# A change to a kernel

A Trainium2 kernel in raw Bass. Each change is traced through the code before it is run; then its result is given, and at the end why.

## The inputs

From the reference program:

~~~python
kernel_name = 'mk_macaron_d1_jaxref_r8_043eac'
_drawn_inputs = setup_inputs
def setup_inputs(seed: int=0):
    np.random.seed(seed)
    _w = jnp.asarray
    def _L0_attn_setup():
        import jax, jax.numpy as jnp
        import numpy as np
        from jax import lax
        N_EMBD = 128
        N_HEAD = 16
        HEAD_DIM = N_EMBD // N_HEAD
        EPS = 1e-06
        B, T = (4, 256)
        def _feature_map(x):
            return jax.nn.elu(x) + 1.0
        key = jax.random.key(seed)
        ks = jax.random.split(key, 5)
        scale = 1.0 / np.sqrt(N_EMBD)
        return {'x': jax.random.normal(ks[0], (B, T, N_EMBD), jnp.float32), 'W_attn': jax.random.normal(ks[1], (N_EMBD, 3 * N_EMBD), jnp.float32) * scale, 'b_attn': jax.random.normal(ks[2], (3 * N_EMBD,), jnp.float32) * 0.01, 'W_proj': jax.random.normal(ks[3], (N_EMBD, N_EMBD), jnp.float32) * scale, 'b_proj': jax.random.normal(ks[4], (N_EMBD,), jnp.float32) * 0.01}
    _L0_attn_in = _L0_attn_setup()
    def _L0_ffn_setup():
        import jax, jax.numpy as jnp
        import numpy as np
        B, S = (4, 64)
        H = 128
        I = 352
        E = 8
        K = 2
        IS = 176
        key = jax.random.key(seed)
        ks = jax.random.split(key, 8)
        def init(k, shape, fan_in):
            return (jax.random.normal(k, shape, jnp.float32) / np.sqrt(fan_in)).astype(jnp.float32)
        return {'hidden_states': jax.random.normal(ks[0], (B, S, H), jnp.float32), 'gate_w': init(ks[1], (H, E), H), 'Wg': init(ks[2], (E, H, I), H), 'Wu': init(ks[3], (E, H, I), H), 'Wd': init(ks[4], (E, I, H), I), 'Sg': init(ks[5], (H, IS), H), 'Su': init(ks[6], (H, IS), H), 'Sd': init(ks[7], (IS, H), IS)}
    _L0_ffn_in = _L0_ffn_setup()
    _d = {'L0_attn_x': _L0_attn_in['x'], 'L0_attn_W_attn': _L0_attn_in['W_attn'], 'L0_attn_b_attn': _L0_attn_in['b_attn'], 'L0_attn_W_proj': _L0_attn_in['W_proj'], 'L0_attn_b_proj': _L0_attn_in['b_proj'], 'L0_ffn_gate_w': _L0_ffn_in['gate_w'], 'L0_ffn_Wg': _L0_ffn_in['Wg'], 'L0_ffn_Wu': _L0_ffn_in['Wu'], 'L0_ffn_Wd': _L0_ffn_in['Wd'], 'L0_ffn_Sg': _L0_ffn_in['Sg'], 'L0_ffn_Su': _L0_ffn_in['Su'], 'L0_ffn_Sd': _L0_ffn_in['Sd']}
    _x0 = _d['L0_attn_x']
    _d['L0_attn_x'] = jax.random.normal(jax.random.fold_in(jax.random.key(seed), 1), (32, 256, 128), dtype=_x0.dtype)
    del _x0
    return _d
def setup_inputs(seed=0):
    import zlib
    import numpy as np
    out = dict(_drawn_inputs(seed))
    spreads = {}
    factors = {'L0_attn_b_attn': 3.526, 'L0_attn_b_proj': 3.795}
    for name, (base, spread) in spreads.items():
        noise = np.random.default_rng([zlib.crc32(name.encode()), seed]).standard_normal(out[name].shape)
        drawn = base * np.exp(spread * noise) if base else spread * noise
        out[name] = jnp.asarray(drawn.astype(out[name].dtype))
    for name, factor in factors.items():
        out[name] = (out[name] * factor).astype(out[name].dtype)
    return out
~~~

## The kernel

This version passes the check below. Parts that the changes do not touch are left out, as marked.

~~~python
import math
from contextlib import ExitStack
import concourse.bass as bass
from concourse import mybir
F32, F16, I32, U32 = mybir.dt.float32, mybir.dt.float16, mybir.dt.int32, mybir.dt.uint32
ALU = mybir.AluOpType
ACT = mybir.ActivationFunctionType
AX = mybir.AxisListType
P = 128
D = 128
E = 8
K = 2
FI = 352
FS = 176
B, S = 32, 256
T = B * S
TILE = P
NJ = 4
GT = NJ * TILE
NG = T // GT
HEADS, HD = 16, 8
BLK = 256
HALVES = BLK // P
NBLK = T * K // BLK + E
# ... lines 25 to 33 left out
SX, SWT, SH, SY, SBIAS = 10, 8, 2, 4, 10
# ... lines 35 to 39 left out
VD = HD + 1
KVW = HEADS * HD * VD
PHASES = 5
LAST = 4
MERGED = 12
COMPLETE = 10
XE = 4
ROWS_AHEAD = 4
def macaron(nc, x, w_attn, b_attn, w_proj, b_proj, gate_w, wg, wu, wd, sg, su, sd, out):
    ctx = ExitStack()
    with ctx:
        def sb(name, shape, dt=F32):
            return ctx.enter_context(nc.sbuf_tensor(name, shape, dt))
        def ps(name, shape, dt=F32):
            return ctx.enter_context(nc.psum_tensor(name, shape, dt))
        def sem(name):
            return ctx.enter_context(nc.semaphore(name))
# ... lines 57 to 59 left out
        PR = sb("PR", [P, NG * NJ * K])
# ... lines 61 to 69 left out
        WSIZE = E * NC * D
        space = sb("space", [P, 3 * WSIZE])
        expert_w = [space[:, w * WSIZE:(w + 1) * WSIZE] for w in range(3)]
        taken = [0]
        def reused(pattern, **sizes):
            n, at = 1, taken[0]
            for size in sizes.values():
                n *= size
            taken[0] += n
            return space[:, at:at + n].rearrange(pattern, **sizes)
# ... lines 80 to 90 left out
        before = sb("before", [P, P], F16)
# ... lines 92 to 111 left out
        which = sb("which", [P, NJ, E], U32)
# ... lines 113 to 130 left out
        past = sb("past", [P, NBLK], F16)
        eb = sb("eb", [P, NBLK])
        rowf = sb("rowf", [P, NBLK])
        block_row = sb("block_row", [P, NBLK])
        row_i = sb("row_i", [P, NBLK], I32)
        exp_i = sb("exp_i", [P, NBLK + 2], I32)
        xe = [sb(f"xe{v}", [P, HALVES, WORDS]) for v in range(XE)]
        eT = [sb(f"eT{u}", [P, 2, BLK], F16) for u in range(2)]
        esil = [sb(f"esil{u}", [P, NC * BLK]) for u in range(2)]
        eh32 = [sb(f"eh32{u}", [P, NC * BLK]) for u in range(2)]
        ehT = [sb(f"ehT{u}", [P, 2, NC, BLK], F16) for u in range(2)]
        ey = [sb(f"ey{u}", [P, HALVES, D]) for u in range(2)]
        places = sb("places", [P, NBLK * HALVES])
# ... lines 144 to 158 stand in the diff
        is_row = sb("is_row", [P, 2])
        ffn = [0]
        PSUM = ps("PSUM", [P, 8 * 512])
        def bank(n, m=1):
            return PSUM[:, 512 * n:512 * (n + m)]
        PT = bank(0).bitcast(F16)
        PL = [bank(1), bank(5)]
# ... lines 166 to 180 left out
        s_small_weights, s_first_tokens, s_tokens = sem("s_small_weights"), sem("s_first_tokens"), sem("s_tokens")
        s_filled, s_constants, s_weights_low, s_weights_high = sem("s_filled"), sem("s_constants"), sem("s_weights_low"), sem("s_weights_high")
        s_expert_weights, s_bias_zeroed = [sem(f"s_expert_weights{w}") for w in range(3)], sem("s_bias_zeroed")
        s_phase = sem("s_phase")
        s_gates_high, s_gates_low = sem("s_gates_high"), sem("s_gates_low")
        s_norm_high, s_norm_low, s_norm_turned, s_xT = sem("s_norm_high"), sem("s_norm_low"), sem("s_norm_turned"), sem("s_xT")
        s_logits, s_chosen, s_positions, s_placed_rows = sem("s_logits"), sem("s_chosen"), sem("s_positions"), sem("s_placed_rows")
        s_margin, s_tanh = sem("s_margin"), sem("s_tanh")
        s_shared_gates, s_shared_ups, s_shared_silu, s_shared_hidden, s_shared_high, s_shared_low, s_shared_out, s_shared_added = (
            sem("s_shared_gates"), sem("s_shared_ups"), sem("s_shared_silu"), sem("s_shared_hidden"), sem("s_shared_high"), sem("s_shared_low"), sem("s_shared_out"), sem("s_shared_added"))
        s_scattered = [sem(f"s_scattered{v}") for v in range(ROWS_AHEAD)]
        s_row_words, s_second_tokens = sem("s_row_words"), sem("s_second_tokens")
        s_row_ends, s_padded, s_tables = sem("s_row_ends"), sem("s_padded"), sem("s_tables")
        s_fresh, s_fresh_turned, s_fresh_T, s_fresh_sums = sem("s_fresh"), sem("s_fresh_turned"), sem("s_fresh_T"), sem("s_fresh_sums")
        s_offsets, s_offsets_turned, s_offsets_T, s_block_sums = (
            sem("s_offsets"), sem("s_offsets_turned"), sem("s_offsets_T"), sem("s_block_sums"))
        s_block_rows = [sem(f"s_block_rows{v}") for v in range(XE)]
        s_block_turned, s_block_T, s_block_products, s_block_silu, s_block_hidden, s_block_high, s_block_low, s_block_out, s_block_results, s_block_places = (
            sem("s_block_turned"), sem("s_block_T"), sem("s_block_products"), sem("s_block_silu"), sem("s_block_hidden"), sem("s_block_high"), sem("s_block_low"),
            sem("s_block_out"), sem("s_block_results"), sem("s_block_places"))
# ... lines 201 to 209 stand in the diff
        s_y, s_y_high, s_y_turned, s_yaT, s_projected, s_attention_added = (
            sem("s_y"), sem("s_y_high"), sem("s_y_turned"), sem("s_yaT"), sem("s_projected"), sem("s_attention_added"))
        s_stored = sem("s_stored")
        def wait(eng, s, v):
            if not isinstance(v, int) or v > 0:
                eng.wait_ge(s, v)
        def phase_end(eng, n):
            eng.drain().then_inc(s_phase, 1)
            eng.wait_ge(s_phase, PHASES * n)
        def pairs(eng, first, last, step, tail=2, head=2):
            for n in range(first, first + head):
                step(n, n % 2)
            with eng.Fori(0, (last - first - head - tail) // 2) as i:
                step(i * 2 + (first + head), 0)
                step(i * 2 + (first + head + 1), 1)
            for n in range(last - tail, last):
                step(n, n % 2)
        def fours(eng, first, last, step):
            for n in range(first, first + XE):
                step(n, n % XE)
            with eng.Fori(0, (last - first - 2 * XE) // XE) as i:
                for v in range(XE):
                    step(i * XE + (first + XE + v), v)
            for n in range(last - XE, last):
                step(n, n % XE)
# ... lines 235 to 265 left out
        def cols(n, width, at=0, size=None):
            return bass.ds(n * width + at, width if size is None else size)
        def X3(n):
            return X[:, cols(n, GT)].rearrange("p (j d) -> p j d", j=NJ)
        block = ctx.enter_context(nc.Block())
        @block.sync
        def _(sp):
            def tokens(ap, g):
                return ap[g * GT:(g + 1) * GT, :].rearrange("(j p) d -> p j d", p=P)
            sp.dma_start(X3(0), tokens(x, 0)).then_inc(s_first_tokens, 16)
            sp.dma_start(X3(1), tokens(x, 1)).then_inc(s_first_tokens, 16)
# ... lines 277 to 287 left out
            for g in range(2, 4):
                sp.dma_start(X3(g), tokens(x, g)).then_inc(s_second_tokens, 16)
            for g in range(4, NG):
                sp.dma_start(X3(g), tokens(x, g)).then_inc(s_tokens, 16)
# ... lines 292 to 299 left out
            def pads(f):
                wait(sp, s_row_ends, f + 1)
# ... lines 302 to 308 left out
            def load_block(f):
                def step(n, v):
                    if isinstance(n, int) and n == (f + 1) * NBLK - 1:
                        sp.wait_ge(s_block_rows[v], (n - v) * (16 // XE))
                        sp.drain().then_inc(s_block_rows[v], 16)
                        return
                    m = n - f * NBLK
                    wait(sp, s_block_T, n - (XE - 1))
                    wait(sp, s_block_places, n - (XE - 1))
                    if isinstance(m, int) and m < XE:
                        at = first_rows[m]
                    else:
                        at = sp.value_load(row_i[0:1, bass.ds(m, 1)], min_val=0, max_val=ROWS - BLK)
                    sp.dma_start(xe[v][:, :, :], routed[bass.ds(at, BLK), :].rearrange("(p h) w -> p h w", p=P)
                                 ).then_inc(s_block_rows[v], 16)
# ... lines 324 to 334 stand in the diff
                             pad_rows[:, :, :]).then_inc(s_padded, 16)
            for f in range(2):
                pads(f)
                sp.wait_ge(s_tables, f + 1)
                first_rows = [sp.value_load(row_i[0:1, m:m + 1], min_val=0, max_val=ROWS - BLK) for m in range(XE)]
# ... lines 340 to 390 stand in the diff
        @block.gpsimd
        def _(pool):
            pool.memset(bias_f[:, :], 0.0)
# ... lines 394 to 404 left out
            pool.memset(exp_i[:, NBLK:NBLK + 2], 0)
# ... lines 406 to 436 left out
            def scatter(n, u):
                pool.wait_ge(s_placed_rows, n + 1)
                pool.wait_ge(s_row_words, n + 1)
                pool.tensor_tensor(ticket[:, u:u + 1], ones32[:, 0:1], ones32[:, 0:1], ALU.mult).then_inc(s_ticket, 1)
# ... lines 441 to 444 left out
            def results(n, u):
                if isinstance(n, int) and n in (NBLK - 1, 2 * NBLK - 1):
                    pool.drain().then_inc(s_carrier, 1)
                    return
                pool.wait_ge(s_block_results, n + 1)
                pool.tensor_tensor(carrier[:, u:u + 1], ones32[:, 0:1], ones32[:, 0:1], ALU.mult).then_inc(s_carrier, 1)
                for h in range(HALVES):
                    pool.indirect_dma_start(result, bass.IndirectOffsetOnAxis(ap=eidx[u][:, h:h + 1], axis=0),
                                            ey[u][:, h, :], None, bounds_check=K * T - 1, oob_is_err=False
                                            ).then_inc(s_results[u], 16)
            def low(n, dst, slot, high, s_high, s_low):
                pool.wait_ge(s_high, n + 1)
                pool.tensor_tensor(dst, xn[:, slot, :, :], high, ALU.subtract).then_inc(s_low, 1)
            def outer(m, q, a):
                pool.wait_ge(s_features, m * 2 + (q + 1))
                k4 = qk[:, q, a, D:2 * D].rearrange("p (h j i) -> p h j i", h=HEADS, j=1).to_broadcast([P, HEADS, VD, HD])
# ... lines 461 to 472 stand in the diff
                ffn[0] = f
                if f == 0:
                    fours(pool, 0, NG, scatter)
                else:
                    def step(m, u, route, attend, ready, settle):
# ... lines 478 to 489 stand in the diff
                            outer(m + 2, 0, 0)
                            outer(m + 2, 0, 1)
                        if settle:
                            scatter(m + (NG - 1), 1 - u)
                    for q in range(2):
                        pool.memset(val[:, q, :, :, HD:VD], 1.0)
                    streams_of(pool, step)
                for v in range(ROWS_AHEAD):
                    pool.wait_ge(s_scattered[v], scattered(f, v))
                phase_end(pool, 2 * f + 1)
# ... lines 500 to 505 stand in the diff
            def part(dst, src):
                return act.activation(dst, src, ACT.Copy, scale=float(2 ** SWT))
            def expert_weights(w, b):
                if not isinstance(w, int):
# ... lines 510 to 513 left out
                for dst, src in weight_parts(w, b):
                    last = part(dst[0], src)
                last.then_inc(s_weights_high, 1)
            def normalize(dst, slot, g):
                xs = X3(g)
                for j in range(NJ):
                    act.activation(dst[:, j, :], xs[:, j, :], ACT.Identity, scale=rstd[:, slot, j:j + 1],
                                   bias=shift[:, slot, j:j + 1])
                act.drain()
            def norm_first(g, v, known):
                act.wait_ge(s_deviations, known)
                wait(act, s_norm_low, g)
                normalize(PXN, v, g)
            def high_first(g, v):
                wait(act, s_scattered[v], (g - v) * (16 * K * NJ // ROWS_AHEAD))
                act.activation(row[v][:, :, 0:D // 2].bitcast(F16), PXN, ACT.Copy).then_inc(s_norm_high, 1)
            def norm(n, u, g):
                act.wait_ge(s_deviations, g + (NG + 3))
                normalize(xn[:, 0, :, :], 0, g)
            def high(n, u, g):
                act.wait_ge(s_scattered[u], (g - u) * (16 * K * NJ // 2) + 16 * K * NJ * NG // ROWS_AHEAD)
                act.activation(row[u][:, :, 0:D // 2].bitcast(F16), xn[:, 0, :, :], ACT.Copy).then_inc(s_norm_high, 1)
            def evacuate(n, u):
                act.wait_ge(s_norm_turned, n + 1)
                act.activation(xT[u][:, :, :], PT[:, :].rearrange("p (a t) -> p a t", a=2), ACT.Copy).then_inc(s_xT, 1)
            def shared_silu(n, c):
                act.wait_ge(s_shared_gates, n * UNITS + (c + 1))
                act.activation(ssil[:, c, :], PS[ffn[0]][c][0][0:SW, :], ACT.Silu,
                               scale=2.0 ** -(SX + SWT)).then_inc(s_shared_silu, 1)
            def shared_high(n):
                act.wait_ge(s_shared_hidden, n * UNITS + UNITS)
                wait(act, s_shared_out, n)
                act.activation(shT[:, 0, :, :], HIDDEN[ffn[0]], ACT.Copy).then_inc(s_shared_high, 1)
            def tanh(n):
                act.wait_ge(s_margin, n + 1)
                act.activation(th[:, :], margin[:, :], ACT.Tanh, scale=0.5 * 2.0 ** -(SX + SWT)).then_inc(s_tanh, 1)
            def words(n, v, g, added=None):
# ... lines 551 to 560 left out
                pr = PR[:, cols(g, NJ * K)].rearrange("p (j k) -> p j k", k=K)
                for k in range(K):
                    last = act.activation(pr[:, :, k], th[:, :], ACT.Copy, scale=0.5 - k, bias=0.5)
                last.then_inc(s_row_words, 1)
            def norm_high(m):
                act.wait_ge(s_deviations, m + (NG + 1))
                normalize(xn[:, 1, :, :], 1, m)
                act.activation(xa[:, 0, :, :], xn[:, 1, :, :], ACT.Copy).then_inc(s_attn_high, 1)
            def norm_evacuate(m):
                act.wait_ge(s_attn_turned, m + 1)
                act.activation(xaT[:, :, :], PT[:, :].rearrange("p (a t) -> p a t", a=2), ACT.Copy).then_inc(s_xaT, 1)
            def features(m, q):
                act.wait_ge(s_qkv_products, m * NJ + (2 * q + 2))
                act.activation(expo[:, q, :, :], PQKV[:, :, 0:2 * D], ACT.Exp, scale=2.0 ** -SF, bias=exp_shift[:, :])
                for a in range(2):
# ... lines 576 to 588 stand in the diff
                act.wait_ge(s_y_turned, m + 1)
                act.activation(yaT[:, 0, :], PT32[:, :], ACT.Copy, scale=float(2 ** SY)).then_inc(s_y_high, 1)
            def silu(n, u):
                act.wait_ge(s_block_products, n + 1)
                act.activation(esil[u][:, :], PSUM[:, 1536 * u:1536 * u + 768], ACT.Silu,
                               scale=2.0 ** -(SX + SWT)).then_inc(s_block_silu, 1)
            def hi(n, u):
                act.wait_ge(s_block_hidden, n + 1)
                act.activation(ehT[u][:, 0, :, :], eh32[u][:, :].rearrange("p (c t) -> p c t", c=NC), ACT.Copy
                               ).then_inc(s_block_high, 1)
            def results(n, u):
                act.wait_ge(s_block_out, n + 1)
                wait(act, s_results[u], res_value(n, u))
                wait(act, s_carrier, n - 1)
                act.activation(eidx[u][:, :], places[:, cols(n - ffn[0] * NBLK, HALVES)], ACT.Copy)
                act.activation(ey[u][:, :, :], PE_Y[:, 0:BLK].rearrange("p (h d) -> p h d", h=HALVES), ACT.Copy,
                               scale=0.5 * 2.0 ** -(SH + SWT)).then_inc(s_block_results, 1)
            def res_value(n, u):
                return (n - u) * (16 * HALVES // 2) - 16 * HALVES * u * ffn[0]
            def experts(f):
                n0, n1 = f * NBLK, (f + 1) * NBLK
                def step(n, u):
                    silu(n, u)
                    hi(n - 1, 1 - u)
                    results(n - 2, u)
# ... lines 614 to 627 left out
                act.drain().then_inc(s_block_results, 1)
            def attention_weights():
# ... lines 630 to 633 left out
                act.activation(bias[:, :], bias_f[:, :], ACT.Copy, scale=2.0 ** SBIAS).then_inc(s_weights_high, 1)
# ... lines 635 to 661 left out
            def streams(m, u, route, attend, ready, settle):
                n = m + NG
                if settle:
                    words(n - 1, 1 - u, m - 1, m if route else None)
# ... lines 666 to 676 stand in the diff
                if route:
                    norm(n, u, m)
                    high(n, u, m)
                if ready:
# ... lines 681 to 683 left out
                if ready:
                    features(m + 2, 0)
                if route:
                    evacuate(n, u)
                if ready:
# ... lines 689 to 691 left out
            ffn[0] = 0
# ... lines 693 to 695 left out
            for w, n in ((GW, E), (SGW, FS), (SUW, FS)):
                last = part(w[:, 0, :], small_w[:, o:o + n])
                o += n
            last.then_inc(s_gates_high, 1)
            norm_first(0, 0, known(0))
            high_first(0, 0)
            evacuate(0, 0)
            part(SDW[0:SW, 0, :], small_w[0:SW, o + 4 * D:o + 4 * D + SC * D]).then_inc(s_weights_high, 1)
# ... lines 704 to 709 stand in the diff
            phase_end(act, 3)
            experts(1)
            phase_end(act, 4)
        @block.tensor
        def _(pe):
# ... lines 715 to 718 left out
            def transpose_group(src, s):
                for part in range(2):
                    for j in range(NJ):
                        mm = pe.transpose(PT[:, part * GT + j * P:part * GT + (j + 1) * P], src(part, j), ident[:, :])
                mm.then_inc(s, 1)
            def transposes(n, u, m=None, ready=False):
                pe.wait_ge(s_norm_low, n + 1)
                if m is None:
                    wait(pe, s_xT, n)
# ... lines 728 to 732 left out
            def logits(n, u, read=0):
                pe.wait_ge(s_xT, n + 1)
                if ffn[0] == 0:
                    wait(pe, s_placed_rows, n)
# ... lines 737 to 754 left out
            def gates(n, u):
                wait(pe, s_shared_silu, n * UNITS)
# ... lines 757 to 760 left out
            def ups(n, u):
                wait(pe, s_shared_low, n)
# ... lines 763 to 766 left out
            def positions(n, read=0):
                pe.wait_ge(s_chosen, n + 1)
                wait(pe, s_sums_read, read)
# ... lines 770 to 790 left out
            def down(n, m=None):
                pe.wait_ge(s_shared_low, n + 1)
                if m is None:
                    wait(pe, s_shared_added, n)
# ... lines 795 to 803 left out
            def attention_transposes(m):
                pe.wait_ge(s_attn_low, m + 1)
                if not isinstance(m, int) or m > 1:
                    pe.wait_ge(s_yaT, m - 1)
                else:
                    wait(pe, s_xaT, m)
                transpose_group(lambda part, j: xa[:, part, j, :], s_attn_turned)
            def qkv_products(m, q, a):
                j = 2 * q + a
                if q == 0:
# ... lines 814 to 816 left out
                    else:
                        wait(pe, s_qkv_parts, m * 2)
                        wait(pe, s_features, m * 2)
# ... lines 820 to 826 left out
            def running_sums(m, q, a):
                j = 2 * q + a
                pe.wait_ge(s_outer, m * NJ + (j + 1))
                wait(pe, s_sums_read, m * NJ + j)
# ... lines 831 to 844 left out
            def project(m):
                if not isinstance(m, int) or m > 1:
                    pe.wait_ge(s_shared_added, m + (NG - 1))
                else:
                    wait(pe, s_attention_added, m)
# ... lines 850 to 858 left out
            def block_transposes(n, v):
                pe.wait_ge(s_block_rows[v], (n - v) * (16 // XE) + 16)
                wait(pe, s_block_T, n)
# ... lines 862 to 872 left out
            def block_gate_up(n, u, e, ahead=None, v=0):
                pe.wait_ge(s_block_T, n + 1)
                wait(pe, s_block_hidden, n - 1)
# ... lines 876 to 883 left out
            def block_down(n, u, e):
                pe.wait_ge(s_block_low, n + 1)
                wait(pe, s_block_results, n)
# ... lines 887 to 893 left out
            def experts(f):
                n0, n1 = f * NBLK, (f + 1) * NBLK
                PASS = 2 * XE
                def step(m, v, e, turn=True, down=True, read=True):
                    n, u, w = m + n0, v % 2, (v + 1) % XE
                    if turn:
                        block_transposes(n + 1, w)
                    block_gate_up(n, u, e[v], m + 1 if read else None, w)
                    if read:
                        e[w] = number(w)
                    if down:
                        block_down(n - 2, u, e[v - 2])
# ... lines 906 to 946 left out
            def streams(m, u, route, attend, ready, settle):
                n = m + NG
                if settle:
                    last = isinstance(m, int) and m >= NG - 1
# ... lines 951 to 1007 left out
        def _(dve):
            def low(dst, src, high, scale):
                return dve.scalar_tensor_tensor(out=dst, in0=src, scalar=float(2 ** scale), in1=high,
                                                op0=ALU.mult, op1=ALU.subtract)
# ... lines 1012 to 1021 left out
            def moments(slot, g):
                xs = X3(g)
                for j in range(NJ):
                    dve.bn_stats(stats[:, slot, j, :], xs[:, j, :])
                dve.drain()
                for j in range(NJ):
                    dve.bn_aggr(mv[:, slot, j, :], stats[:, slot, j, :])
            def deviations(count, first=0, last=2):
                q = slice(first, last)
                v, y, a, h = var[:, q, :], rstd[:, q, :], newton[:, q, :], shift[:, q, :]
                dve.drain()
                dve.tensor_scalar(v, mv[:, q, :, 1], EPS_LN, KAPPA * 2.0 ** (-2 * SX), ALU.add, ALU.mult)
                dve.drain()
                dve.tensor_scalar(y.bitcast(I32), v.bitcast(I32), -0.5, float(0x5f3759df), ALU.mult, ALU.add)
                dve.drain()
                dve.tensor_tensor(a, y, y, ALU.mult)
                dve.drain()
                dve.tensor_tensor(a, a, v, ALU.mult)
                dve.drain()
                dve.scalar_tensor_tensor(out=h, in0=a, scalar=R1, in1=a, op0=ALU.add, op1=ALU.mult)
                dve.drain()
                dve.scalar_tensor_tensor(out=y, in0=h, scalar=R2, in1=y, op0=ALU.add, op1=ALU.mult)
                dve.drain()
                dve.tensor_tensor(a, y, y, ALU.mult)
                dve.drain()
                dve.scalar_tensor_tensor(out=a, in0=a, scalar=-0.5 / KAPPA, in1=v, op0=ALU.mult, op1=ALU.mult)
                dve.drain()
                dve.scalar_tensor_tensor(out=y, in0=a, scalar=1.5, in1=y, op0=ALU.add, op1=ALU.mult)
                dve.drain()
                dve.scalar_tensor_tensor(out=shift[:, q, :], in0=mv[:, q, :, 0], scalar=-1.0, in1=y, op0=ALU.mult,
                                         op1=ALU.mult).then_inc(s_deviations, count)
            def choose(n, u, g):
                wait(dve, s_row_words, n)
# ... lines 1055 to 1069 left out
                dve.tensor_tensor(chosen[:, :, :], pick[:, 0, :, :], pick[:, 1, :, :], ALU.add).then_inc(s_chosen, 1)
            def place(n, u, g):
# ... lines 1072 to 1081 left out
                wait(dve, s_ticket, n - 1)
                dve.tensor_reduce(idx[u][:, :, :], pk[:, :, :, :], AX.X, ALU.max).then_inc(s_placed_rows, 1)
            def shared(n, c):
                dve.wait_ge(s_shared_silu, n * UNITS + (c + 1))
                dve.wait_ge(s_shared_ups, n * UNITS + (c + 1))
                dve.scalar_tensor_tensor(out=HIDDEN[ffn[0]][:, c, :], in0=PS[ffn[0]][c][1][0:SW, :], scalar=2.0 ** (SH - SX - SWT),
                                         in1=ssil[:, c, :], op0=ALU.mult, op1=ALU.mult).then_inc(s_shared_hidden, 1)
            def shared_low(n):
                dve.wait_ge(s_shared_high, n + 1)
                low(shT[:, 1, :, :], HIDDEN[ffn[0]], shT[:, 0, :, :], 0).then_inc(s_shared_low, 1)
            def shared_add(n, g):
                dve.wait_ge(s_shared_out, n + 1)
                xg = X[:, cols(g, GT)]
                dve.scalar_tensor_tensor(out=xg, in0=POS[ffn[0]], scalar=0.5 * 2.0 ** -(SH + SWT), in1=xg,
                                         op0=ALU.mult, op1=ALU.add).then_inc(s_shared_added, 1)
# ... lines 1097 to 1128 left out
            def block_mult(n, u):
                dve.wait_ge(s_block_silu, n + 1)
                at = 1536 * u + NC * BLK
                dve.scalar_tensor_tensor(out=eh32[u][:, :], in0=PSUM[:, at:at + NC * BLK], scalar=2.0 ** (SH - SX - SWT),
                                         in1=esil[u][:, :], op0=ALU.mult, op1=ALU.mult).then_inc(s_block_hidden, 1)
            def block_in(n, v, m):
                dve.wait_ge(s_block_turned, n + 1)
                dve.tensor_copy(eT[v % 2][:, :, :], PE_T[:, 0:2 * BLK].rearrange("p (a t) -> p a t", a=2)).then_inc(s_block_T, 1)
                dve.scalar_tensor_tensor(out=places[:, cols(m, HALVES)], in0=xe[v][:, :, WORDS - 1], scalar=eb[:, bass.ds(m, 1)],
                                         in1=xe[v][:, :, WORDS - 2], op0=ALU.not_equal, op1=ALU.add).then_inc(s_block_places, 1)
            def block_low(n, u):
                dve.wait_ge(s_block_high, n + 1)
                low(ehT[u][:, 1, :, :], eh32[u][:, :].rearrange("p (c t) -> p c t", c=NC), ehT[u][:, 0, :, :], 0
                    ).then_inc(s_block_low, 1)
            def experts(f):
                n0, n1 = f * NBLK, (f + 1) * NBLK
                def step(n, v, ahead=True, merge=None):
                    u = v % 2
                    if ahead:
                        block_in(n + 1, (v + 1) % XE, n + 1 - n0)
                    if merge is not None:
                        combine_last(*merge, 0)
                    block_low(n - 1, 1 - u)
                    block_mult(n, u)
                    if merge is not None:
                        dve.drain()
                        combine_last(*merge, 1)
                block_in(n0, 0, 0)
                block_in(n0 + 1, 1, 1)
                block_mult(n0, 0)
# ... lines 1159 to 1199 stand in the diff
                                         op0=ALU.min, op1=ALU.max).then_inc(s_features, 1)
            def attend(m, q, a):
                j = 2 * q + a
                dve.wait_ge(s_running_sums, m * NJ + (j + 1))
                q4 = qk[:, q, a, 0:D].rearrange("p (h j i) -> p h j i", h=HEADS, j=1).to_broadcast([P, HEADS, VD, HD])
                dve.tensor_tensor(prod[:, a, :].rearrange("p (h j i) -> p h j i", h=HEADS, j=VD),
                                  PKV[:, :].rearrange("p (h j i) -> p h j i", h=HEADS, j=VD), q4, ALU.mult).then_inc(s_sums_read, 1)
                dve.drain()
                dve.tensor_reduce(num[:, j, :, :], prod[:, a, :].rearrange("p (h j i) -> p h j i", h=HEADS, j=VD),
                                  AX.X, ALU.add)
            def divide(m):
                dve.drain()
                dve.tensor_scalar(rden[:, :, :], num[:, :, :, HD], EPS_DEN * 4.0 ** SF, None, ALU.add)
# ... lines 1213 to 1215 left out
                dve.tensor_tensor(y32[:, :, :].rearrange("p j (h i) -> p j h i", h=HEADS), num[:, :, :, 0:HD],
                                  rden[:, :, :].rearrange("p j (h i) -> p j h i", i=1).to_broadcast([P, NJ, HEADS, HD]),
                                  ALU.mult).then_inc(s_y, 1)
            def y_low(m):
                dve.wait_ge(s_y_high, m + 1)
                low(yaT[:, 1, :], PT32[:, :], yaT[:, 0, :], SY).then_inc(s_yaT, 1)
# ... lines 1222 to 1226 left out
            def down_weights():
                dve.wait_ge(s_weights_high, 1)
                o = E + 2 * FS + 4 * D
                low(SDW[0:SW, 1, :], small_w[0:SW, o:o + SC * D], SDW[0:SW, 0, :], SWT).then_inc(s_weights_low, 1)
# ... lines 1231 to 1289 left out
            deviations(1, 0, 1)
            moments(1, 1)
            dve.wait_ge(s_gates_high, 1)
            o = 0
            for w, n in ((GW, E), (SGW, FS), (SUW, FS)):
                last = low(w[:, 1, :], small_w[:, o:o + n], w[:, 0, :], SWT)
                o += n
            last.then_inc(s_gates_low, 1)
# ... lines 1298 to 1301 left out
            moments(2, 2)
            moments(3, 3)
            choose(0, 0, 0)
            groups(dve, first_ffn)
# ... lines 1306 to 1311 stand in the diff
                end = isinstance(m, int) and m == NG
# ... lines 1313 to 1322 stand in the diff
                    attend(m + 1, 0, 1)
                if settle:
                    shared(n - 1, 1)
# ... lines 1326 to 1333 left out
                        ends()
                        tables(1)
                    shared_low(n - 1)
# ... lines 1337 to 1344 stand in the diff
                    features(m + 2, 1)
                if attending:
                    divide(m + 1)
                if settle:
                    shared_add(n - 1, m - 1)
                if route:
                    choose(n, u, m)
                if attending:
                    y_low(m + 1)
                if ready:
                    attend(m + 2, 0, 0)
# ... lines 1356 to 1372 stand in the diff
    import numpy as _np
    import concourse.bacc as _bacc
    from concourse import mybir as _mybir
    from concourse.bass_utils import run_bass_kernel_spmd as _run
# ... lines 1377 to 1388 left out
~~~

## The check

Each version is built for the chip and then run in the instruction-level simulator with its race detector on. The run must end, and the outputs must be finite and agree with the reference within bounds. A version can fail by a data race, a semaphore race, a deadlock, NaN or inf, wrong values, a read of memory that it has not written, or a refusal by the build. The simulator fills memory that was never written with NaN and refuses most reads of bytes that still belong to an earlier tile.

## Change 1, to the kernel above

~~~diff
--- before.py
+++ after.py
@@ -144,15 +144,14 @@
         eidx = [sb(f"eidx{u}", [P, HALVES], U32) for u in range(2)]
         carrier = sb("carrier", [P, 2])
         ticket = sb("ticket", [P, ROWS_AHEAD])
-        Y = [reused("p (j k d) -> p j k d", j=NJ, k=K, d=D) for u in range(2)]
-        YL = [space[:, u * K * GT:(u + 1) * K * GT].rearrange("p (j k d) -> p j k d", j=NJ, k=K) for u in range(LAST)]
+        YL = [reused("p (j k d) -> p j k d", j=NJ, k=K, d=D) for u in range(LAST)]
         xa = sb("xa", [P, 2, NJ, D], F16)
         xaT = sb("xaT", [P, 2, GT], F16)
         expo = sb("expo", [P, 2, 2, 2 * D])
         qk = sb("qk", [P, 2, 2, 2 * D])
         val = sb("val", [P, 2, 2, HEADS, VD])
         kv = reused("p (q a w) -> p q a w", q=2, a=2, w=KVW)
-        num = reused("p (j h v) -> p j h v", j=NJ, h=HEADS, v=VD)
+        num = sb("num", [P, NJ, HEADS, VD])
         rden = sb("rden", [P, NJ, HEADS])
         y32 = reused("p (j d) -> p j d", j=NJ, d=D)
         yaT = sb("yaT", [P, 2, GT], F16)
@@ -201,9 +200,8 @@
         s_carrier = sem("s_carrier")
         s_ticket = sem("s_ticket")
         s_results = [sem("s_results0"), sem("s_results1")]
-        s_Y = [sem("s_Y0"), sem("s_Y1")]
         s_YL = [sem(f"s_YL{u}") for u in range(LAST)]
-        s_combined, s_weighed, s_deviations = sem("s_combined"), sem("s_weighed"), sem("s_deviations")
+        s_combined, s_deviations = sem("s_combined"), sem("s_deviations")
         s_attn_high, s_attn_low, s_attn_turned, s_xaT = sem("s_attn_high"), sem("s_attn_low"), sem("s_attn_turned"), sem("s_xaT")
         s_qkv_products, s_qkv_parts, s_features, s_outer, s_running_sums, s_sums_read = (
             sem("s_qkv_products"), sem("s_qkv_parts"), sem("s_features"), sem("s_outer"), sem("s_running_sums"), sem("s_sums_read"))
@@ -324,11 +322,50 @@
                 return step
             def results(g):
                 return result[bass.ds(g * (GT * K), GT * K), :].rearrange("(p j k) d -> p j k d", p=P, k=K)
-            def load_results(g, u):
-                wait(sp, s_combined, g - 1)
-                sp.dma_start(Y[u], results(g)).then_inc(s_Y[u], 16)
             def load_last(g, u):
                 sp.dma_start(YL[u], results(g)).then_inc(s_YL[u], 16)
+            def store(g):
+                sp.wait_ge(s_combined, g + (NG + 1))
+                sp.dma_start(out[bass.ds(g * GT, GT), :].rearrange("(j p) d -> p j d", p=P), X3(g)).then_inc(s_stored, 16)
+            def landed(f, g):
+                if not isinstance(g, int):
+                    sp.wait_ge(s_block_results, g * NJ + (f * NBLK + COMPLETE + 3))
+                    return
+                for u in range(2):
+                    sp.wait_ge(s_results[u], 16 * HALVES * (f * (NBLK // 2 - u) + COMPLETE // 2 + 1 - u + g * (NJ // 2)))
+            def merged(f, g, u):
+                landed(f, g)
+                if f == 0:
+                    wait(sp, s_combined, g - (LAST - 1))
+                load_last(g, u)
+                if f and (not isinstance(g, int) or g >= 2):
+                    store(g - 2)
+            def expert_loads(f):
+                block_of = load_block(f)
+                for n in range(XE):
+                    block_of(f * NBLK + n, n)
+                with sp.Fori(0, LAST - 1) as i:
+                    for v in range(XE):
+                        block_of(i * XE + (f * NBLK + XE + v), v)
+                for g in range(LAST):
+                    for v in range(XE):
+                        block_of(f * NBLK + LAST * XE + g * XE + v, v)
+                        if v == 2:
+                            merged(f, g, g)
+                with sp.Fori(0, MERGED // LAST - 1) as i:
+                    for u in range(LAST):
+                        for v in range(XE):
+                            block_of(i * (LAST * XE) + (f * NBLK + 2 * LAST * XE + u * XE + v), v)
+                            if v == 2:
+                                merged(f, i * LAST + (LAST + u), u)
+                for g in range(MERGED, MERGED + 2):
+                    for v in range(XE):
+                        block_of(f * NBLK + LAST * XE + g * XE + v, v)
+                        if v == 2:
+                            merged(f, g, g % LAST)
+                sp.drain().then_inc(s_phase, 1)
+                for g in range(MERGED + 2, NG):
+                    merged(f, g, g % LAST)
             sp.wait_ge(s_filled, 1)
             for e in range(E):
                 sp.dma_start(routed[E * REGION + e * BLK:E * REGION + (e + 1) * BLK, :].rearrange("(p h) w -> p h w", p=P),
@@ -340,51 +377,7 @@
                 sp.drain().then_inc(s_phase, 1)
                 for v in range(ROWS_AHEAD):
                     sp.wait_ge(s_scattered[v], scattered(f, v))
-                if f == 0:
-                    fours(sp, 0, NBLK, load_block(0))
-                    sp.drain().then_inc(s_phase, 1)
-                    for u in range(2):
-                        sp.wait_ge(s_results[u], 16 * HALVES * (NBLK // 2 - u))
-                    pairs(sp, 0, NG, load_results)
-            def store(g):
-                sp.wait_ge(s_combined, g + (NG + 1))
-                sp.dma_start(out[bass.ds(g * GT, GT), :].rearrange("(j p) d -> p j d", p=P), X3(g)).then_inc(s_stored, 16)
-            def landed(g):
-                if not isinstance(g, int):
-                    sp.wait_ge(s_block_results, g * NJ + (NBLK + COMPLETE + 3))
-                    return
-                for u in range(2):
-                    sp.wait_ge(s_results[u], 16 * HALVES * (NBLK // 2 - u + COMPLETE // 2 + 1 - u + g * (NJ // 2)))
-            def merged(g, u, stored=True):
-                landed(g)
-                load_last(g, u)
-                if stored:
-                    store(g - 2)
-            block_of = load_block(1)
-            for n in range(XE):
-                block_of(NBLK + n, n)
-            with sp.Fori(0, LAST - 1) as i:
-                for v in range(XE):
-                    block_of(i * XE + (NBLK + XE + v), v)
-            for g in range(LAST):
-                for v in range(XE):
-                    block_of(NBLK + LAST * XE + g * XE + v, v)
-                    if v == 2:
-                        merged(g, g, g >= 2)
-            with sp.Fori(0, MERGED // LAST - 1) as i:
-                for u in range(LAST):
-                    for v in range(XE):
-                        block_of(i * (LAST * XE) + (NBLK + 2 * LAST * XE + u * XE + v), v)
-                        if v == 2:
-                            merged(i * LAST + (LAST + u), u)
-            for g in range(MERGED, MERGED + 2):
-                for v in range(XE):
-                    block_of(NBLK + LAST * XE + g * XE + v, v)
-                    if v == 2:
-                        merged(g, g % LAST)
-            sp.drain().then_inc(s_phase, 1)
-            for g in range(MERGED + 2, NG):
-                merged(g, g % LAST)
+                expert_loads(f)
             for g in range(NG - 2, NG):
                 store(g)
             sp.wait_ge(s_stored, 16 * NG)
@@ -461,12 +454,6 @@
                 v4 = val[:, q, a, :, :].rearrange("p h (j i) -> p h j i", i=1).to_broadcast([P, HEADS, VD, HD])
                 pool.tensor_tensor(kv[:, q, a, :].rearrange("p (h j i) -> p h j i", h=HEADS, j=VD), k4, v4, ALU.mult
                                    ).then_inc(s_outer, 1)
-            def combine(g, u):
-                pool.wait_ge(s_weighed, g - 1)
-                for k in range(K):
-                    pool.tensor_tensor(X3(g), X3(g), Y[u][:, :, k, :], ALU.add)
-                    last = pool.drain()
-                last.then_inc(s_combined, 1)
             def row_low(n, u):
                 low(n, row[u][:, :, D // 2:D].bitcast(F16), 0, row[u][:, :, 0:D // 2].bitcast(F16), s_norm_high, s_norm_low)
             for f in range(2):
@@ -478,12 +465,10 @@
                         if attend:
                             pool.wait_ge(s_deviations, m + (NG + 3))
                             outer(m + 1, 1, 0)
-                        if ready:
+                        if ready and not (isinstance(m, int) and m == -2):
                             low(m + 2, xa[:, 1, :, :], 1, xa[:, 0, :, :], s_attn_high, s_attn_low)
                         if attend:
                             outer(m + 1, 1, 1)
-                        if ready and not (isinstance(m, int) and m in (-2, NG - 3)):
-                            combine(m + 3, 1 - u)
                         if route:
                             row_low(m + NG, u)
                         if ready:
@@ -500,6 +485,8 @@
                 pairs(pool, f * NBLK, (f + 1) * NBLK, results)
                 for u in range(2):
                     pool.wait_ge(s_results[u], 16 * HALVES * (NBLK // 2 - u) * (f + 1))
+                if f == 0:
+                    low(0, xa[:, 1, :, :], 1, xa[:, 0, :, :], s_attn_high, s_attn_low)
                 phase_end(pool, 2 * f + 2)
         @block.scalar
         def _(act):
@@ -576,13 +563,6 @@
                     last = act.activation(val[:, q, a, :, 0:HD], PG[a][:, 2 * D:3 * D].rearrange("p (h j) -> p h j", h=HEADS),
                                           ACT.Copy, scale=2.0 ** -SF)
                 last.then_inc(s_qkv_parts, 1)
-            def weigh(g, u):
-                act.wait_ge(s_Y[u], (g - u) * (16 // 2) + 16)
-                for k in range(K):
-                    for j in range(NJ):
-                        last = act.activation(Y[u][:, j, k, :], Y[u][:, j, k, :], ACT.Copy,
-                                              scale=PR[:, cols(g, NJ * K, j * K + k, 1)])
-                last.then_inc(s_weighed, 1)
             def residual(m):
                 act.activation(X[:, bass.ds((m + 1) * GT - GT, GT)], POS[1], ACT.Copy, scale=2.0 ** -(SY + SWT)).then_inc(s_attention_added, 1)
             def y_high(m):
@@ -666,11 +646,9 @@
                 elif route:
                     act.wait_ge(s_projected, m + 1)
                     residual(m)
-                if ready and not (isinstance(m, int) and m in (-2, NG - 3)):
-                    weigh(m + 3, 1 - u)
                 if settle:
                     shared_silu(n - 1, 0)
-                if ready:
+                if ready and not (isinstance(m, int) and m == -2):
                     norm_high(m + 2)
                 if settle:
                     shared_silu(n - 1, 1)
@@ -704,6 +682,7 @@
             groups(act, first_ffn)
             phase_end(act, 1)
             experts(0)
+            norm_high(0)
             phase_end(act, 2)
             ffn[0] = 1
             streams_of(act, streams)
@@ -1159,41 +1138,34 @@
                 block_in(n0 + 2, 2, 2)
                 block_low(n0, 0)
                 block_mult(n0 + 1, 1)
-                plain = LAST if f else (NBLK - 4) // XE
-                with dve.Fori(0, plain) as i:
+                with dve.Fori(0, LAST) as i:
                     for b in range(XE):
                         step(i * XE + (n0 + 2 + b), (2 + b) % XE)
-                if f:
-                    with dve.Fori(0, MERGED // LAST) as i:
-                        for g in range(LAST):
-                            for b in range(XE):
-                                step(i * (LAST * XE) + (n0 + LAST * XE + 2 + g * XE + b), (2 + b) % XE, merge=(i * LAST + g, g, b))
-                    for b in range(XE):
-                        step(n0 + (LAST + MERGED) * XE + 2 + b, (2 + b) % XE, merge=(MERGED, 0, b))
+                with dve.Fori(0, MERGED // LAST) as i:
+                    for g in range(LAST):
+                        for b in range(XE):
+                            step(i * (LAST * XE) + (n0 + LAST * XE + 2 + g * XE + b), (2 + b) % XE, merge=(i * LAST + g, g, b))
+                for b in range(XE):
+                    step(n0 + (LAST + MERGED) * XE + 2 + b, (2 + b) % XE, merge=(MERGED, 0, b))
                 step(n1 - 2, 2, ahead=False)
                 block_low(n1 - 2, 0)
                 dve.drain().then_inc(s_block_T, 1)
                 dve.drain().then_inc(s_block_hidden, 1)
                 dve.drain().then_inc(s_block_low, 1)
                 dve.drain().then_inc(s_block_places, 1)
-            def combine_first(g):
-                dve.wait_ge(s_Y[g], 16)
-                xs = X3(g)
-                for k in range(K):
-                    for j in range(NJ):
-                        dve.scalar_tensor_tensor(out=xs[:, j, :], in0=Y[g][:, j, k, :],
-                                                 scalar=PR[:, cols(g, NJ * K, j * K + k, 1)], in1=xs[:, j, :],
-                                                 op0=ALU.mult, op1=ALU.add)
-                    last = dve.drain()
-                last.then_inc(s_combined, 1)
             def combine_last(g, u, j, k):
                 if j == 0 and k == 0:
-                    dve.wait_ge(s_YL[u], (g - u) * (16 // LAST) + 16)
+                    dve.wait_ge(s_YL[u], (g - u) * (16 // LAST) + (16 + ffn[0] * (16 * NG // LAST)))
                 x1 = X3(g)[:, j, :]
                 last = dve.scalar_tensor_tensor(out=x1, in0=YL[u][:, j, k, :], scalar=PR[:, cols(g, NJ * K, j * K + k, 1)],
                                                 in1=x1, op0=ALU.mult, op1=ALU.add)
                 if j == NJ - 1 and k == K - 1:
                     last.then_inc(s_combined, 1)
+            def combine_rest(g):
+                for k in range(K):
+                    for j in range(NJ):
+                        combine_last(g, g % LAST, j, k)
+                    dve.drain()
             def features(m, q):
                 dve.wait_ge(s_qkv_parts, m * 2 + (q + 1))
                 dve.scalar_tensor_tensor(out=qk[:, q, :, :], in0=expo[:, q, :, :], scalar=2.0 ** SF, in1=PQKV[:, :, 0:2 * D],
@@ -1306,6 +1278,8 @@
             shared_add(NG - 1, NG - 1)
             phase_end(dve, 1)
             experts(0)
+            moments(1, 0)
+            deviations(1)
             phase_end(dve, 2)
             def streams(m, u, route, attending, ready, settle):
                 n = m + NG
@@ -1313,10 +1287,8 @@
                 if route:
                     dve.wait_ge(s_attention_added, m + 1)
                     moments(0, m)
-                if route or ready:
+                if (route or ready) and not (isinstance(m, int) and m == -2):
                     deviations(1)
-                if isinstance(m, int) and m == -2:
-                    combine_first(1)
                 if settle:
                     shared(n - 1, 0)
                 if attending:
@@ -1337,8 +1309,9 @@
                 if ready:
                     features(m + 2, 0)
                 if ready and not (isinstance(m, int) and m == NG - 3):
-                    dve.wait_ge(s_combined, m + 4)
                     moments(1, m + 3)
+                if isinstance(m, int) and m < 1:
+                    combine_rest(m + (MERGED + 3))
                 if attending:
                     attend(m + 1, 1, 1)
                 if ready:
@@ -1356,17 +1329,12 @@
             ffn[0] = 1
             for u in range(2):
                 dve.tensor_scalar(row[u][:, :, WORDS - 2], row[u][:, :, WORDS - 2], float(-K * (T - 2 * GT)), None, ALU.add)
-            combine_first(0)
-            moments(1, 0)
             streams_of(dve, streams)
             phase_end(dve, 3)
             experts(1)
             phase_end(dve, 4)
             for g in range(MERGED + 1, NG):
-                for k in range(K):
-                    for j in range(NJ):
-                        combine_last(g, g % LAST, j, k)
-                    dve.drain()
+                combine_rest(g)
 _INS = ['L0_attn_x', 'L0_attn_W_attn', 'L0_attn_b_attn', 'L0_attn_W_proj', 'L0_attn_b_proj', 'L0_ffn_gate_w',
         'L0_ffn_Wg', 'L0_ffn_Wu', 'L0_ffn_Wd', 'L0_ffn_Sg', 'L0_ffn_Su', 'L0_ffn_Sd']
 def kernel(**inputs):
~~~

### Trace

1. Hunks in order.
- Buffers: `Y` goes; `YL` takes four slots through `reused`; `num` becomes its own tensor.
- Semaphores: `s_Y` and `s_weighed` go; `s_YL` and `s_combined` stay.
- SP: `load_results` goes; `expert_loads(f)` runs for both f, with `landed(f, g)` and `merged(f, g, u)`.
- Pool: `combine` goes; `low(0, xa...)` is added after experts(0) and skipped at m = -2.
- ACT: `weigh` goes; `norm_high(0)` moves before `phase_end(act, 2)`.
- DVE: experts merges in both f; `combine_first` goes; `combine_rest` is added; the `combine_last` wait gains an `ffn[0]` term; `moments(1, 0)` and `deviations(1)` move before phase 2; `combine_rest(m + (MERGED + 3))` enters streams.

2. Space. With FI = 352, NC is 3, so WSIZE = 8*3*128 = 3072 and `space` has 9216 floats. YL takes 4*1024 = 4096, kv 4*1152 = 4608, y32 512: total 9216, exactly full. Moving `num` (576 floats, 2304 bytes) outside is what makes this fit. Any further `reused` call would be in lines left out; the printed ones fit. YL overlaps neither kv nor y32, which matters because YL now stays live into the f = 1 streams.

3. Does YL overwrite staged expert weights in experts(0)? `merged(0, 0, 0)` first loads after `landed`, that is, after expert block results 0 to 10 are scattered, hence after phase 1. The conversion of the staged weights lies in omitted lines; nothing printed puts it later.

4. Does `landed` cover the data at f = 0? For integer g it asks parity 0 for 6 + 2g blocks and parity 1 for 5 + 2g, so blocks 0 to 4g+10. By count, groups up to g hold 1024(g+1) rows, and eight experts occupy at most 4(g+1)+7 = 4g+11 blocks. The bound agrees if the table orders blocks by first use; that table code is omitted. For loop values the wait is s_block_results >= 4g+13, meaning ACT did n = 4g+12, which itself waited for scatters of n-2; the same set results.

5. SP against DVE in experts(0). SP issues load g after block 16+4g+2, and needs results through 4g+12, already loaded. DVE reaches `combine_last(g, u, 0, 0)` at step n = 18+4g, after `block_in(19+4g)`. Block 19+4g is issued by SP just after merged(g). Slot reuse: `wait(sp, s_combined, g - (LAST - 1))`; for g = 4 this is 1, group 0 finished at DVE step 21, while SP is at block 34. For g = 15 it is 12, met in experts(0), which merges 0 to 12. No cycle here. DVE trips: 4*4 + 3*16 + 4 = 68, equal to the old 17*4.

6. s_YL counts at f = 0. Slot 1 is loaded for g = 1, 5, 9, 13: values 16, 32, 48, 64. The wait is `(g - u) * (16 // LAST) + (16 + ffn[0] * (16 * NG // LAST))`. With ffn[0] = 0: g = 1 gives 16, g = 9 gives 48. In experts(1) with ffn[0] = 1: g = 1 gives 80, the fifth load of the slot. Both agree, provided `ffn[0]` holds the phase of the loads.

7. Pulled-forward normalisation. DVE does `moments(1, 0)`, `deviations(1)` after experts(0), the seventeenth increment; ACT's `norm_high(0)` waits s_deviations >= 0+17. Pool's `low(0, ...)` waits s_attn_high >= 1, given by that `norm_high`. At m = -2 all three are skipped; m = -1 gives 18, and `norm_high(1)` waits 18. At m = 0 `norm` waits 19, also met. X(0) was fully merged on DVE long before, with drains between. The rewrite of rstd at m = -1 comes after the phase 2 barrier, hence after ACT's reads. This closes.

8. Removed waits. No printed line still waits on s_weighed or s_Y, and DVE's wait on `s_combined` before `moments(1, m + 3)` left with Pool's `combine`; the writer of X is now DVE itself.

9. Which phase does `combine_rest` in streams see? It handles groups 13, 14, 15 of f = 0 at m = -2, -1, 0. The question is the value of `ffn[0]` when those instructions are traced. The DVE text reads `ffn[0] = 1`, then the two `dve.tensor_scalar(row[u]...)`, then `streams_of(dve, streams)`. `ffn` is a Python list read while building, so it is 1 throughout streams (`PS[ffn[0]]` and `POS[ffn[0]]` rely on that). `combine_rest` calls `combine_last(g, g % LAST, j, k)` with no phase argument and sets nothing.

10. Numbers at m = -2: g = 13, u = 1, k = 0, j = 0 is the first call, so the wait is emitted: (13-1)*4 + 16 + 1*64 = 128. From step 6, s_YL[1] stands at 64 after all f = 0 loads. The value meant was 64. For g = 14, u = 2: also 128 against 64; g = 15 likewise.

11. Can s_YL[1] still reach 128? It needs loads f = 1, g = 1, 5, 9, 13. `merged(1, 1, 1)` comes in `expert_loads(1)`, after SP's waits on scatters and tables of f = 1 and after `landed(1, 1)`, which needs expert results of f = 1. Those follow `phase_end(..., 3)`, to which DVE contributes after `streams_of`. DVE is stopped inside it at m = -2. DVE runs its queue in order, so nothing behind the wait proceeds: no `y_low`, no `choose`, no place rows, hence no scatters and no tables. SP, Pool, ACT and PE each stop in turn. The cycle is closed on every schedule.

12. Is m = -2 surely an integer trip? The same function tests `isinstance(m, int) and m == -2` to skip `deviations`, and the head of the pipeline before group 0 must be unrolled. Even one such trip suffices.

13. Weighing. Experts(0) merging, slot reuse, the early normalisation and the space total close on printed lines or depend on omitted ones. The stop in step 11 is certain: the wait for 128 in the first `combine_rest` of the f = 1 streams, with only 64 ever supplied before phase 3. Earlier faults would need omitted lines. The forecast is a deadlock.

Verdict before the run: it deadlocks (chance of passing: 3 in 100).

### Result

The version failed with a data race.

~~~text
RaceCondition: Single-core race (core 0)
READ(val) without proper synchronization with prior op WRITE(val) which is Pool instruction #395, but this READ is only synchronized with Pool instructions through #394.
Prior Instruction I-2761 :  PL Memset wait:S[s_phase]>=10 out=[dt.float32@val_set+8:[[576, 128], [9, 32]]] mode=Const constant=1065353216 
Current Instruction I-2764 :  PL TensorTensor wait:S[s_features]>=1 out=[dt.float32@space_set+4096:[[9216, 128], [1, 1152]]] in=[dt.float32@qk_set+128:[[1024, 128], [8, 16], [0, 9], [1, 8]], dt.float32@val_set:[[576, 128], [1, 144], [0, 8]]] op=AluOpType.mult  update:S[s_outer]++1
~~~

## Trying a fix

The READ, Pool's TensorTensor I-2764, is `outer(0, 0, 0)`. WRITE #395, I-2761, is the q = 0 memset of `val`; the READ is ordered only after Pool's #394. Its `s_features` wait formerly implied the memset's completion: `low(0, xa...)` followed the memsets on Pool, and its `s_attn_low` fed the transposes, products and `features`. The change put that `low` before `phase_end`, so the chain starts ahead of the memsets. A repair must complete the q = 0 memset before the first `outer`; one `pool.drain()` after both memsets covers q = 0 and q = 1 and keeps the early normalisation. A second fault is still hidden: as steps 9 to 11 found, `combine_rest` in streams waits for 128 while `s_YL` stands at 64. A phase argument there supplies 64.

~~~diff
--- before.py
+++ after.py
@@ -479,4 +479,5 @@
                     for q in range(2):
                         pool.memset(val[:, q, :, :, HD:VD], 1.0)
+                    pool.drain()
                     streams_of(pool, step)
                 for v in range(ROWS_AHEAD):
@@ -1154,7 +1155,7 @@
                 dve.drain().then_inc(s_block_low, 1)
                 dve.drain().then_inc(s_block_places, 1)
-            def combine_last(g, u, j, k):
+            def combine_last(g, u, j, k, back=0):
                 if j == 0 and k == 0:
-                    dve.wait_ge(s_YL[u], (g - u) * (16 // LAST) + (16 + ffn[0] * (16 * NG // LAST)))
+                    dve.wait_ge(s_YL[u], (g - u) * (16 // LAST) + (16 + (ffn[0] - back) * (16 * NG // LAST)))
                 x1 = X3(g)[:, j, :]
                 last = dve.scalar_tensor_tensor(out=x1, in0=YL[u][:, j, k, :], scalar=PR[:, cols(g, NJ * K, j * K + k, 1)],
@@ -1162,8 +1163,8 @@
                 if j == NJ - 1 and k == K - 1:
                     last.then_inc(s_combined, 1)
-            def combine_rest(g):
+            def combine_rest(g, back=0):
                 for k in range(K):
                     for j in range(NJ):
-                        combine_last(g, g % LAST, j, k)
+                        combine_last(g, g % LAST, j, k, back)
                     dve.drain()
             def features(m, q):
@@ -1312,5 +1313,5 @@
                     moments(1, m + 3)
                 if isinstance(m, int) and m < 1:
-                    combine_rest(m + (MERGED + 3))
+                    combine_rest(m + (MERGED + 3), 1)
                 if attending:
                     attend(m + 1, 1, 1)
~~~

The drain completes both memsets before any `outer`, whatever chain leads to `s_features`. In streams the three waits become 64, which the f = 0 loads supply without DVE's further progress; experts(1) and the final calls keep the later counts. No buffer or increment is added. The remaining risk is an ordering that the removed `combine` or `weigh` supplied to a left-out line. The printed counts and slot reuse close, so passing is likely. Chance of passing: 82 in 100.

The patched version passed the check.

The passing run confirms both mends together: the race on `val` is gone, and the f = 1 streams get past the waits of 64. No run tested either hunk alone, and the patched version was not run on a chip. The patch cures the race with a true ordering. It gives up only the freedom of Pool's first f = 1 work to start before the memsets finish. Moving the memsets before the early `low` would likely do as well.

## Why change 1 failed

The deciding rule is in the message: a read must be synchronized with the prior write, on one engine too.

The second fault's rule: a wait must be reachable by increments that do not themselves depend on the waiting engine's later work. `ffn[0]` is read while the kernel is built and is 1 throughout the streams, so the phase term of the wait has to be set to the phase of the loads that the wait counts. The patch does this with `ffn[0] - back`.

Chip, not run: both operands start at partition 0, so each Q7 core reads what it wrote itself. The Trainium skill's page "GPSIMD Engine Reference" names the hazard for a different core's writes, and each core takes its instructions in order. Likely only the checker objects to the missing order.

The trace in hindsight. Step 7 went wrong. It followed "Pool's `low(0, ...)` waits s_attn_high >= 1" for its inputs and closed, without asking what the call's old place between the memsets and the first `outer` had ordered. The Pool hunk printed the answer: with `low` now skipped at m = -2, where `combine` was already skipped before the change, nothing printed remains between `pool.memset(val...)` and `outer(m + 2, 0, 0)`.

Steps 9 to 11 rest on a sound recount. That second fault is real by the code, though no run stopped on it: the race showed first, and the patched version no longer has the wait for 128.

Step 13 ranked it wrongly, and its sentence "Earlier faults would need omitted lines" is false: the memsets and the `outer` call are both printed. In DVE's trip m = -2, `features(m + 2, 0)` precedes `combine_rest`. `s_features` therefore reaches 1 and Pool's racing read issues whether or not DVE then stops.

To carry over. When a call is moved or skipped, list what its semaphore increment ordered behind it on its own engine as well as its inputs; here a memset and a later read on Pool depended on it.
